# A change to a kernel

A Trainium2 kernel in Tile for eight cores. Each change is traced through the code before it is run; then its result is given, and at the end why.

## The inputs

From the reference program:

~~~python
kernel_name = 'mk_decoder_preln_d1_seqx_r8_b1c0e4'
~~~

The reference program's inputs, by name, type and shape, before any split over the cores:

~~~text
x: bfloat16 [16, 128, 256]
ctx_2048: bfloat16 [16, 128, 256]
L0_attn_W_qkv: bfloat16 [256, 768]
L0_attn_b_qkv: bfloat16 [768]
L0_attn_W_out: bfloat16 [256, 256]
L0_attn_b_out: bfloat16 [256]
L0_xattn_Wh: bfloat16 [2, 128, 128]
L0_xattn_wg_w: bfloat16 [256, 256]
L0_xattn_wo_w: bfloat16 [256, 256]
L0_xattn_gn_gamma: bfloat16 [256]
L0_xattn_gn_beta: bfloat16 [256]
L0_ffn_W_up: bfloat16 [256, 256]
L0_ffn_W_down: bfloat16 [256, 256]
L0_ffn_W_gate: bfloat16 [8, 256]
L0_ffn_W_expert: bfloat16 [256, 256]
~~~

## The kernel

This version passes the check below.

~~~python
import numpy as np
import ml_dtypes
from concourse import bass, mybir
from concourse.libnrt import PhysicalAddress, logical_to_physical_core_id
from concourse.kernels.custom_comms.operand import get_peer_info
BF = mybir.dt.bfloat16
F32 = mybir.dt.float32
ALU = mybir.AluOpType
ACTF = mybir.ActivationFunctionType
AX = mybir.AxisListType
N_CORES = 8
NEG = -1e30
def input_shard_spec():
    quad = ("core_b", "hbm")
    return {"x": (quad, "core_a", None), "ctx_2048": (quad, None, None)}
def _constants():
    p = np.arange(128)
    k = np.arange(64)
    ident = np.eye(128)
    mask = np.where(k[None, :] <= (p % 64)[:, None], 0.0, NEG)
    par = np.stack([(p // 16) % 2 == 0, (p // 16) % 2 == 1], axis=1).astype(np.float64)
    blob = np.concatenate([ident, -ident, mask, par], axis=1).astype(ml_dtypes.bfloat16)
    gam = 1.0 - 2.0 ** (-5.0 - np.arange(2, dtype=np.float64))
    idx = np.arange(128, dtype=np.float64)
    expo = idx[None, :] - idx[:, None]
    D = np.where(expo[None] <= 0, gam[:, None, None] ** expo[None], 0.0)
    Dn = D / np.sqrt(D.sum(axis=-1))[:, None, :] / np.sqrt(128.0)
    per = [Dn[:, 64 * w : 64 * w + 64, :].reshape(128, 128) for w in range(2)]
    dn = np.concatenate([per[r // 4] for r in range(N_CORES)], axis=0).astype(np.float32)
    return blob, np.ascontiguousarray(dn)
def _pa(arm, logical):
    at = PhysicalAddress.from_phys(logical_to_physical_core_id(logical))
    return PhysicalAddress(arm.pa.node_id, at.rid, at.pnc)
def _bc(ap, n):
    return ap.unsqueeze(2).to_broadcast([ap.shape[0], ap.shape[1], n])
def _bm(ap, n):
    return ap.unsqueeze(1).to_broadcast([ap.shape[0], n, ap.shape[1]])
def kernel(tc, ins, outs):
    nc = tc.nc
    out = outs[0]
    blob, dn = _constants()
    c_blob = nc.inline_tensor(blob, name="c_blob")
    c_dn = nc.inline_tensor(dn, name="c_dn")
    V, A, P, T, S = nc.vector, nc.scalar, nc.gpsimd, nc.tensor, nc.sync
    ET = mybir.EngineType
    with tc.sbuf_pool(name="sb", bufs=1) as sb, tc.psum_pool(name="psr", bufs=8) as psr:
        def bank(name, cols=512, dt=F32):
            return psr.tile([128, cols], dt, name=name, tag="r")
        def tbank(name):
            return bank(name, 1024, BF)
        def sbt(name, shape, dt=BF):
            return sb.tile(shape, dt, name=name)
        def mm(o, l, r, start=False):
            T.matmul(o, lhsT=l, rhs=r, start=start, stop=True, skip_group_check=True)
        def w_tile(key):
            return sbt(key, [128, 2, 256])
        def w_load(eng, w, key):
            eng.dma_start(out=w[:, :, 0:256], in_=ins[key].rearrange("(k p) n -> p k n", p=128))
        x = sbt("x", [128, 2, 256])
        cst = sbt("cst", [128, 322])
        ident, negid, mask = cst[:, 0:128], cst[:, 128:256], cst[:, 256:320]
        wqkv = sbt("wqkv", [128, 2, 768])
        brow = sbt("brow", [128, 256])
        ctx = sbt("ctx", [128, 4, 256])
        wh = sbt("wh", [128, 2, 128])
        wout, wo, wg = w_tile("L0_attn_W_out"), w_tile("L0_xattn_wo_w"), w_tile("L0_xattn_wg_w")
        wup, wdn = w_tile("L0_ffn_W_up"), w_tile("L0_ffn_W_down")
        wex = sbt("wex", [128, 2, 256])
        wgt = sbt("wgt", [128, 2, 8])
        wgate = sbt("wgate", [128, 256])
        rows = sbt("rows", [128, 768])
        rows2 = sbt("rows2", [128, 128])
        bvb = sbt("bvb", [128, 2])
        vcf = sbt("vcf", [128, 4], F32)
        dnt = sbt("dnt", [128, 128], F32)
        ones = sbt("ones", [128, 512])
        eps = sbt("eps", [128, 2], F32)
        vbd = sbt("vbd", [128, 4, 8, 34])
        parf = sbt("parf", [128, 2], F32)
        ev = sbt("ev", [128, 3, 128])
        fin = sbt("fin", [128, 16, 256])
        bsrc = ins["L0_attn_b_qkv"]
        V.memset(ones[:], 1.0)
        V.memset(rows2[:], 0.0)
        V.memset(wgate[:], 0.0)
        P.memset(rows[:], 0.0)
        P.memset(brow[:], 0.0)
        P.dma_start(out=rows[0:1, :], in_=bsrc[:].unsqueeze(0))
        P.dma_start(out=brow[0:1, :], in_=ins["L0_attn_b_out"][:].unsqueeze(0))
        qkv_src = ins["L0_attn_W_qkv"].rearrange("(k p) n -> p k n", p=128)
        xv = ins["x"].rearrange("(t b) s f -> t (b s) f", b=2)
        S.dma_start(out=x[:, 0, :], in_=xv[0])
        A.dma_start(out=x[:, 1, :], in_=xv[1])
        S.dma_start(out=cst[:], in_=c_blob[:, :])
        S.dma_start(out=wqkv[:, :, 0:512], in_=qkv_src[:, :, 0:512])
        S.dma_start(out=wqkv[:, :, 512:768], in_=qkv_src[:, :, 512:768])
        w_load(S, wout, "L0_attn_W_out")
        S.dma_start(out=ctx[:], in_=ins["ctx_2048"].rearrange("b p f -> p b f"))
        S.dma_start(out=wh[:], in_=ins["L0_xattn_Wh"].rearrange("h d e -> d h e"))
        w_load(S, wo, "L0_xattn_wo_w")
        S.dma_start(out=rows2[0:2, :], in_=ins["L0_xattn_gn_gamma"].rearrange("(c p) -> c p", p=128))
        S.dma_start(out=rows2[2:4, :], in_=ins["L0_xattn_gn_beta"].rearrange("(c p) -> c p", p=128))
        w_load(S, wup, "L0_ffn_W_up")
        w_load(S, wdn, "L0_ffn_W_down")
        w_load(S, wg, "L0_xattn_wg_w")
        S.dma_start(out=wgate[0:8, :], in_=ins["L0_ffn_W_gate"][:, :])
        w_load(S, wex, "L0_ffn_W_expert")
        pid = nc.sync.partition_id()
        S.dma_start(out=dnt[:], in_=c_dn[bass.ds(pid * 128, 128), :])
        P.memset(fin[:], 0.0)
        with (
            tc.collective(replica_groups=[list(range(N_CORES))], shared_outs=[ev[:], fin[:]], sems=5) as cc,
            tc.manual_schedule(engines={ET.PE, ET.Activation, ET.DVE, ET.Pool}),
        ):
            A.preload_act_table_set("natural_log_exp_and_others")
            V.memset(eps[:, 0:1], 1e-5)
            V.memset(eps[:, 1:2], 1e-3)
            V.memset(vbd[:], 0.0)
            V.memset(vbd[0:64, :, :, 16:17], 1.0)
            V.memset(vbd[64:128, :, :, 33:34], 1.0)
            def warm(n, dep=None):
                wb = bank("warm")
                for _ in range(n):
                    l = ones[:, 0:128] if dep is None else dep
                    mm(wb[:], l, ones[:], True)
            warm(5)
            def rsqrt(o, var, e, scale=1.0):
                A.activation(out=o, in_=var, func=ACTF.Ln, bias=eps[:, e : e + 1], scale=scale)
                A.activation(out=o, in_=o, func=ACTF.Exp, scale=-0.5)
            def stats(src):
                st = sb.tile([128, 6], F32, name="st", tag="st", bufs=4)
                V.bn_stats(out=st[:], in_=src)
                mv = sb.tile([128, 2], F32, name="mv", tag="mv", bufs=4)
                V.bn_aggr(out=mv[:], in_=st[:])
                return mv
            def std(mv):
                rs = sb.tile([128, 1], F32, name="rs", tag="rs", bufs=4)
                rsqrt(rs[:], mv[:, 1:2], 0)
                return rs
            def norm(dst, src, mv, rs):
                V.tensor_scalar(out=dst, in0=src, scalar1=mv[:, 0:1], scalar2=rs[:], op0=ALU.subtract, op1=ALU.mult)
            def tr2(src, name):
                ps = tbank(name)
                for k in range(2):
                    T.transpose(ps[:, 128 * k : 128 * k + 128], src[:, 128 * k : 128 * k + 128], ident)
                return ps[:, 0:256].rearrange("p (k n) -> p k n", k=2)
            xn = [sbt(f"xn{t}", [128, 256]) for t in range(2)]
            xnt = sbt("xnt", [128, 2, 256])
            mv0 = stats(x[:, 0, :])
            rs0 = std(mv0)
            mv1 = stats(x[:, 1, :])
            rs1 = std(mv1)
            norm(xn[0][:], x[:, 0, :], mv0, rs0)
            norm(xn[1][:], x[:, 1, :], mv1, rs1)
            ss = [bank(f"S{j}") for j in range(4)]
            def mask_add(j, start=False):
                mm(ss[j][:].rearrange("p (g n) -> p g n", g=8), ident, _bm(mask, 8), start)
            mask_add(0, True)
            mask_add(1, True)
            wjk = sbt("wjk", [128, 256])
            wsum = sbt("wsum", [128, 4], F32)
            nwm = sbt("nwm", [128, 4], F32)
            woutc = sbt("woutc", [128, 2, 256])
            sel = sbt("sel", [128, 64])
            def row_sums(w_, c):
                for k in range(2):
                    A.activation(out=wjk[:], in_=w_[:, k, :], func=ACTF.Copy, accum_out=wsum[:, c + k : c + k + 1])
                P.tensor_scalar(out=nwm[:, c : c + 2], in0=wsum[:, c : c + 2], scalar1=-1.0 / 256, scalar2=1.0, op0=ALU.mult, op1=ALU.mult)
            row_sums(wout, 0)
            for k in range(2):
                P.tensor_scalar(out=woutc[:, k, :], in0=wout[:, k, :], scalar1=nwm[:, k : k + 1], scalar2=1.0, op0=ALU.add, op1=ALU.mult)
            P.tensor_tensor(out=sel[:], in0=ident[:, 0:64], in1=ident[:, 64:128], op=ALU.add)
            xbc = sbt("xbc", [128, 2, 256])
            brepc = sbt("brepc", [128, 256])
            nb = sbt("nb", [128, 1], F32)
            for t, mv_ in ((0, mv0), (1, mv1)):
                P.tensor_scalar(out=xbc[:, t, :], in0=x[:, t, :], scalar1=mv_[:, 0:1], scalar2=1.0, op0=ALU.subtract, op1=ALU.mult)
            t0 = tr2(xn[0], "xnt0")
            V.tensor_copy(out=xnt[:, :, 0:128], in_=t0)
            t1 = tr2(xn[1], "xnt1")
            V.tensor_copy(out=xnt[:, :, 128:256], in_=t1)
            bps = bank("bps")
            for k in range(2):
                mm(bps[:, k : k + 1], rows[:, 512 + 128 * k : 640 + 128 * k], ones[:, 0:1], k == 0)
            V.tensor_copy(out=bvb[:], in_=bps[:, 0:2])
            V.tensor_copy(out=parf[:], in_=cst[:, 320:322])
            qb = bank("Q")
            for f in range(2):
                mm(qb[:, 256 * f : 256 * f + 256], rows[:, 128 * f : 128 * f + 128], ones[:, 0:256], f == 0)
            qt = [sbt(f"qt{f}", [128, 256]) for f in range(2)]
            kk = sbt("kk", [128, 2, 2, 256])
            kb = [bank(f"K{f}") for f in range(2)]
            for f in range(2):
                for k in range(2):
                    mm(kb[f][:, 0:256], wqkv[:, k, 256 + 128 * f : 384 + 128 * f], xnt[:, k, :], k == 0)
            for f in range(2):
                for k in range(2):
                    mm(qb[:, 256 * f : 256 * f + 256], wqkv[:, k, 128 * f : 128 * f + 128], xnt[:, k, :])
            def k_dve(f, e):
                V.tensor_scalar(out=kk[:, e, f, :], in0=kb[f][:, 0:256], scalar1=parf[:, e : e + 1], scalar2=None, op0=ALU.mult)
            A.activation(out=kk[:, 1, 1, :], in_=kb[1][:, 0:256], func=ACTF.Copy, scale=parf[:, 1:2])
            k_dve(0, 0)
            k_dve(0, 1)
            k_dve(1, 0)
            for f in range(2):
                A.copy(out=qt[f][:], in_=qb[:, 256 * f : 256 * f + 256])
            vps = bank("V")
            wv = wqkv[:, :, 512:768].rearrange("p k (c e d) -> p k c e d", e=2, d=16)
            for g in range(4):
                for k in range(2):
                    for e in range(2):
                        mm(
                            vps[64 * e : 64 * e + 64, 128 * g : 128 * g + 128].rearrange("p (c d) -> p c d", c=8),
                            xnt[:, k, 64 * g : 64 * g + 64],
                            wv[:, k, :, e, :],
                            k == 0,
                        )
            for f in range(2):
                for t in range(2):
                    for j in range(4):
                        for bb in range(2):
                            r = slice(32 * j, 32 * j + 32)
                            c = slice(128 * t + 64 * bb, 128 * t + 64 * bb + 64)
                            g = 128 * (2 * t + f)
                            mm(
                                ss[j][64 * bb : 64 * bb + 64, g : g + 128].rearrange("p (e n) -> p e n", e=2),
                                qt[f][r, c],
                                kk[r, :, f, c],
                                f == 0 and t == 0 and j >= 2,
                            )
            for e in range(2):
                r = slice(64 * e, 64 * e + 64)
                A.copy(out=vbd[r, :, :, 17 * e : 17 * e + 16], in_=vps[r].rearrange("p (g c d) -> p g c d", g=4, c=8))
            es, ets, etp, os_ = [], [], [], []
            def etr(j):
                ps = tbank(f"ET{j}")
                for g in range(4):
                    T.transpose(ps[:, 128 * g : 128 * g + 128], es[j][:, 128 * g : 128 * g + 128], ident)
                etp.append(ps)
            def eev(j):
                et = [sb.tile([128, 256], BF, name=f"et{t}", tag="et", bufs=8) for t in range(2)]
                for t in range(2):
                    V.tensor_copy(out=et[t][:], in_=etp[j][:, 256 * t : 256 * t + 256])
                ets.append(et)
            def pv(j, t):
                for f in range(2):
                    for bb in range(2):
                        pr = 4 * f + j
                        mm(
                            os_[t][64 * bb : 64 * bb + 64, 34 * pr : 34 * pr + 34],
                            ets[j][t][:, 128 * f + 64 * bb : 128 * f + 64 * bb + 64],
                            vbd[:, 2 * t + bb, pr, :],
                            True,
                        )
            for j in (2, 3):
                mask_add(j)
            cps = tbank("cps")
            for i in range(8):
                T.transpose(cps[:, 128 * i : 128 * i + 128], ctx[:, i // 2, 128 * (i % 2) : 128 * (i % 2) + 128], ident)
            xb = [bank(f"xb{t}") for t in range(2)]
            xbv = [xb[t][:, 0:256] for t in range(2)]
            brep = sbt("brep", [128, 256])
            def seed(t):
                mm(xbv[t], ident, x[:, t, :], True)
                mm(xbv[t], ident, brep[:])
            def soft_max(j):
                m = sb.tile([128, 8], BF, name="m", tag="m", bufs=4)
                sv = ss[j][:].rearrange("p (g n) -> p g n", g=8)
                V.tensor_reduce(out=m[:], in_=sv, op=ALU.max, axis=AX.X)
                mm(sv, negid, _bc(m[:], 64))
            def soft_exp(j):
                e = sb.tile([128, 512], BF, name="e", tag="e", bufs=4)
                A.activation(out=e[:], in_=ss[j][:], func=ACTF.Exp, scale=0.25)
                es.append(e)
            row_sums(wo, 2)
            soft_max(0)
            soft_exp(0)
            sps = xb[1][:, 256:512]
            mm(sps, ones[:, 0:128], brow[:], True)
            for k in range(2):
                mm(sps, bvb[:, k : k + 1].to_broadcast([128, 128]), wout[:, k, :])
            soft_max(1)
            soft_exp(1)
            wps = tbank("whT")
            T.transpose(wps[:, 0:128], rows2[:, :], ident)
            for h in range(2):
                T.transpose(wps[:, 128 + 128 * h : 256 + 128 * h], wh[:, h, :], ident)
            soft_max(2)
            soft_exp(2)
            etr(0)
            soft_max(3)
            soft_exp(3)
            wht = sbt("wht", [128, 2, 128])
            V.tensor_copy(out=wht[:], in_=wps[:, 128:384].rearrange("p (h n) -> p h n", h=2))
            V.tensor_copy(out=vcf[:], in_=wps[:, 0:4])
            etr(1)
            gps = xb[0][:, 256:512]
            wrp = xb[1][:, 0:2]
            for h in range(2):
                mm(gps[:, 128 * h : 128 * h + 128], wht[:, h, :], wht[:, h, :], h == 0)
                mm(wrp[:, h : h + 1], wht[:, h, :], ones[:, 0:1], h == 0)
            eev(0)
            etr(2)
            eev(1)
            etr(3)
            eev(2)
            eev(3)
            ctxt = sbt("ctxt", [128, 4, 2, 128])
            cpv = cps[:].rearrange("p (b h n) -> p b h n", b=4, h=2)
            gm = sbt("gm", [128, 2, 128])
            bsum = sbt("bsum", [128, 1], F32)
            A.activation(out=brep[:], in_=sps, func=ACTF.Copy, accum_out=bsum[:])
            A.copy(out=gm[:], in_=gps[:, 0:256].rearrange("p (h n) -> p h n", h=2))
            wr = sbt("wr", [128, 2])
            A.activation(out=wr[:], in_=wrp[:, 0:2], func=ACTF.Copy, scale=-1.0 / 256)
            for i in range(2):
                A.copy(out=ctxt[:, 2 * i : 2 * i + 2], in_=cpv[:, 2 * i : 2 * i + 2])
            os_ += [bank(f"O{t}") for t in range(2)]
            for j in range(4):
                for t in range(2):
                    pv(j, t)
            for t in range(2):
                seed(t)
            P.tensor_scalar(out=nb[:], in0=bsum[:], scalar1=-1.0 / 256, scalar2=1.0, op0=ALU.mult, op1=ALU.mult)
            P.tensor_scalar(out=brepc[:], in0=brep[:], scalar1=nb[:], scalar2=1.0, op0=ALU.add, op1=ALU.mult)
            for t in range(2):
                P.tensor_tensor(out=xbc[:, t, :], in0=xbc[:, t, :], in1=brepc[:], op=ALU.add)
            wgc, wbc, wgo, wbo = [sbt(n, [128, 2, 256]) for n in ("wgc", "wbc", "wgo", "wbo")]
            for w_, c0, cen in ((wbc, 2, True), (wgc, 0, True), (wbo, 2, False), (wgo, 0, False)):
                for k in range(2):
                    sc = vcf[:, c0 + k : c0 + k + 1]
                    if cen:
                        P.tensor_scalar(out=w_[:, k, :], in0=wo[:, k, :], scalar1=nwm[:, 2 + k : 3 + k], scalar2=sc, op0=ALU.add, op1=ALU.mult)
                    else:
                        P.tensor_scalar(out=w_[:, k, :], in0=wo[:, k, :], scalar1=sc, scalar2=1.0, op0=ALU.mult, op1=ALU.mult)
            at = [sbt(f"at{t}", [128, 256]) for t in range(2)]
            att = [sbt(f"att{t}", [128, 2, 128]) for t in range(2)]
            ovs = [os_[t][:, 0:272].rearrange("p (h d) -> p h d", h=16) for t in range(2)]
            rsum = [sbt(f"rsum{t}", [128, 16], F32) for t in range(2)]
            hps = [bank(f"H{h}") for h in range(2)]
            hh = [sbt(f"hh{h}", [128, 4, 128]) for h in range(2)]
            for t in range(2):
                V.reciprocal(out=rsum[t][:], in_=ovs[t][:, :, 16])
            for t in range(2):
                V.tensor_tensor(
                    out=at[t][:].rearrange("p (h d) -> p h d", h=16), in0=ovs[t][:, :, 0:16], in1=_bc(rsum[t][:], 16), op=ALU.mult
                )
            def hmm(h):
                mm(hps[h][:].rearrange("p (b n) -> p b n", b=4), gm[:, h, :], ctxt[:, :, h, :], True)
                A.copy(out=hh[h][:], in_=hps[h][:].rearrange("p (b n) -> p b n", b=4))
            hmm(0)
            x1v = []
            def x1_seed(t):
                x1v.append(bank(f"x1{t}")[:, 0:256].rearrange("p (k n) -> p k n", k=2))
                for k in range(2):
                    mm(x1v[t][:, k, :], xbc[:, t, 128 * k : 128 * k + 128], ident, k == 0)
            V.tensor_copy(out=att[0][:], in_=tr2(at[0], "att0"))
            x1_seed(0)
            V.tensor_copy(out=att[1][:], in_=tr2(at[1], "att1"))
            hmm(1)
            x1t = [sbt(f"x1t{t}", [128, 2, 128]) for t in range(2)]
            for t in range(2):
                for k in range(2):
                    mm(xbv[t], att[t][:, k, :], wout[:, k, :])
                if t == 1:
                    x1_seed(1)
                for k in range(2):
                    for k2 in range(2):
                        mm(x1v[t][:, k, :], woutc[:, k2, 128 * k : 128 * k + 128], att[t][:, k2, :])
            pt = [sbt(f"pt{t}", [128, 2, 128]) for t in range(2)]
            ptp = [bank(f"pt{t}") for t in range(2)]
            def scores(t):
                for h in range(2):
                    for bb in range(2):
                        mm(ptp[t][64 * bb : 64 * bb + 64, 128 * h : 128 * h + 128], x1t[t][:, h, 64 * bb : 64 * bb + 64], hh[h][:, 2 * t + bb, :], True)
            dgs = [sbt(f"dgs{t}", [128, 64]) for t in range(2)]
            dg = [sbt(f"dg{t}", [128, 128]) for t in range(2)]
            mv, rs = [None, None], [None, None]
            mv[0] = stats(xbv[0])
            A.copy(out=x1t[0][:], in_=x1v[0])
            scores(0)
            rs[0] = sb.tile([128, 1], F32, name="rs", tag="rs", bufs=4)
            rs[1] = sb.tile([128, 1], F32, name="rs", tag="rs", bufs=4)
            A.activation(out=rs[0][:], in_=mv[0][:, 1:2], func=ACTF.Ln, bias=eps[:, 0:1])
            mv[1] = stats(xbv[1])
            A.copy(out=x1t[1][:], in_=x1v[1])
            wupt = sbt("wupt", [128, 2, 256])
            wdnt = sbt("wdnt", [128, 2, 256])
            def wtr(src):
                wps = tbank("wT")
                for kd in range(2):
                    for ob in range(2):
                        c = 256 * kd + 128 * ob
                        T.transpose(wps[:, c : c + 128], src[:, ob, 128 * kd : 128 * kd + 128], ident)
                return wps[:, 0:512].rearrange("p (k n) -> p k n", k=2)
            wdn_ps = wtr(wdn)
            scores(1)
            A.activation(out=rs[0][:], in_=rs[0][:], func=ACTF.Exp, scale=-0.5)
            rsqrt(rs[1][:], mv[1][:, 1:2], 0)
            V.tensor_copy(out=pt[0][:], in_=ptp[0][:, 0:256].rearrange("p (h n) -> p h n", h=2))
            A.copy(out=pt[1][:], in_=ptp[1][:, 0:256].rearrange("p (h n) -> p h n", h=2))
            for t in range(2):
                V.tensor_scalar(out=dgs[t][:], in0=sel[:], scalar1=rs[t][:], scalar2=None, op0=ALU.mult)
            vw = sbt("vw", [128, 4, 2, 128])
            vb = sbt("vb", [128, 8])
            vbp = ptp[0][:, 256:264]
            def v_mm(b2):
                p_ = bank(f"vw{b2}")
                for b in (2 * b2, 2 * b2 + 1):
                    for h in range(2):
                        i = 2 * (b % 2) + h
                        mm(p_[:, 128 * i : 128 * i + 128], ctxt[:, b, h, :], wh[:, h, :], True)
                        mm(vbp[:, 2 * b + h : 2 * b + h + 1], ctxt[:, b, h, :], wr[:, h : h + 1], True)
                return p_[:].rearrange("p (b h n) -> p b h n", b=2, h=2)
            vw0p = v_mm(0)
            A.copy(out=vw[:, 0:2], in_=vw0p)
            A.copy(out=wdnt[:], in_=wdn_ps)
            pp = bank("pp")
            for t in range(2):
                if t == 1:
                    gt_ps = tbank("gT")
                    for kd in range(2):
                        T.transpose(gt_ps[:, 128 * kd : 128 * kd + 128], wgate[:, 128 * kd : 128 * kd + 128], ident)
                for h in range(2):
                    mm(pp[64 * h : 64 * h + 64, 0:128], dgs[t][:], pt[t][:, h, :], t == 0)
            for t in range(2):
                V.tensor_scalar(out=dg[t][:], in0=ident, scalar1=rs[t][:], scalar2=None, op0=ALU.mult)
            pm = sbt("pm", [128, 128])
            V.tensor_tensor(out=pm[:], in0=pp[:, 0:128], in1=dnt[:], op=ALU.mult)
            for arm in tc.SwitchCoreId([ET.Pool], n=128):
                base = arm.logical - arm.logical % N_CORES
                rank = arm.logical % N_CORES
                q, w = rank % 4, rank // 4
                for d in (2, 1, 3):
                    peer = get_peer_info(arm.pa, _pa(arm, base + (q + d) % 4 + 4 * w))
                    cc.remote_dma(
                        ev[:, d - 1, :],
                        pm[:],
                        remote_sem=cc.sems[0],
                        pid=peer.peer_pid,
                        routing_id=peer.peer_routing_id,
                        dma_engine_mask=peer.peer_dma_mask,
                    )
                froms = [get_peer_info(_pa(arm, base + (q - d) % 4 + 4 * w), arm.pa) for d in (1, 2, 3)]
                cc.wait_inc(cc.sems[0], sum(f.peer_dma_mask.bit_count() for f in froms), acquire=[ev[:]])
            V.tensor_copy(out=wgt[:], in_=gt_ps[:, 0:256].rearrange("p (k n) -> p k n", k=2)[:, :, 0:8])
            rg = sbt("rg", [128, 2, 256])
            gps = bank("gate")
            def gate(eb):
                for t in range(2):
                    for k in range(2):
                        c = 256 * eb + 128 * t
                        mm(gps[:, c : c + 128], wg[:, k, 128 * eb : 128 * eb + 128], x1t[t][:, k, :], eb == 0 and t == 0 and k == 0)
            gate(0)
            rbp = bank("rb")
            rb2 = sbt("rb2", [128, 256], F32)
            for t in range(2):
                mm(rbp[:, 128 * t : 128 * t + 128], ones[:, 0:128], dg[t][:], t == 0)
            gate(1)
            V.tensor_copy(out=rb2[:], in_=rbp[:, 0:256])
            V.scalar_tensor_tensor(
                out=rg[:], in0=gps[:].rearrange("p (k n) -> p k n", k=2), scalar=0.0, in1=_bm(rb2[:], 2), op0=ALU.max, op1=ALU.mult
            )
            vw1p = v_mm(1)
            V.tensor_copy(out=vb[:], in_=vbp)
            A.copy(out=vw[:, 2:4], in_=vw1p)
            xcp = bank("xcp")
            xcv = xcp[:].rearrange("p (t k n) -> p t k n", t=2, k=2)
            for t in range(2):
                mm(xcv[:, t, :, :], ident, x1t[t][:], t == 0)
            ps = bank("A")
            mm(ps[:, 0:128], pm[:], ident, True)
            V.tensor_copy(out=wupt[:], in_=wtr(wup))
            for r in range(3):
                mm(ps[:, 0:128], ev[:, r, :], ident)
            aabs = sbt("aabs", [128, 128])
            amat = sbt("amat", [128, 2, 64])
            A.activation(out=aabs[:], in_=ps[:, 0:128], func=ACTF.Abs)
            V.tensor_scalar(out=amat[:].rearrange("p h n -> p (h n)"), in0=aabs[:], scalar1=1.0, scalar2=None, op0=ALU.max)
            xct = sbt("xct", [128, 2, 2, 128])
            rgv = rg[:].rearrange("p e (t n) -> p e t n", t=2)
            for k in range(2):
                for eb in range(2):
                    mm(xcv[:, :, k, :], wbc[:, eb, 128 * k : 128 * k + 128], rgv[:, eb, :, :])
            V.tensor_copy(out=xct[:], in_=xcv)
            def res_beta(t):
                for eb in range(2):
                    mm(xbv[t], rg[:, eb, 128 * t : 128 * t + 128], wbo[:, eb, :])
            ot = [[bank(f"ot{t}{eb}") for eb in range(2)] for t in range(2)]
            for t in range(2):
                for eb in range(2):
                    for bb in range(2):
                        b = 2 * t + bb
                        o = ot[t][eb][:, 64 * bb : 64 * bb + 64]
                        mm(o, vw[:, b, eb, :], amat[:, eb, :], bb == 0)
                        for h in range(2):
                            mm(o, vb[:, 2 * b + h : 2 * b + h + 1].to_broadcast([128, 128]), amat[:, h, :])
            z = [sbt(f"z{t}", [128, 2, 128]) for t in range(2)]
            zr = [sbt(f"zr{t}", [128, 2, 128]) for t in range(2)]
            sq = [sbt(f"sq{t}", [128, 2, 128]) for t in range(2)]
            rb = [sbt(f"rb{t}", [128, 128], F32) for t in range(2)]
            rt = [sbt(f"rt{t}", [128, 2, 128]) for t in range(2)]
            jk = sbt("jk", [128, 256])
            v3 = sbt("v3", [128, 2], F32)
            r3 = sbt("r3", [128, 2], F32)
            ru = [sbt(f"ru{t}", [128, 2, 128]) for t in range(2)]
            gt = [sbt(f"gt{t}", [128, 16], F32) for t in range(2)]
            y = [sbt(f"y{t}", [128, 256], F32) for t in range(2)]
            res = [sbt(f"res{t}", [128, 256]) for t in range(2)]
            x3 = [sbt(f"x3{t}", [128, 256], F32) for t in range(2)]
            vp = []
            def square(t, eb):
                o = ot[t][eb][:, 0:128]
                A.activation(out=sq[t][:, eb, :], in_=o, func=ACTF.Square)
                V.tensor_tensor(out=z[t][:, eb, :], in0=o, in1=rg[:, eb, 128 * t : 128 * t + 128], op=ALU.mult)
            def var(t):
                vp.append(bank(f"var{t}")[:, 0:128])
                for eb in range(2):
                    mm(vp[t], ones[:, 0:128], sq[t][:, eb, :], eb == 0)
                rsqrt(rb[t][:], vp[t], 1, 1.0 / 256)
            def proj(t):
                p3v.append(bank(f"p3{t}")[:, 0:256].rearrange("p (k n) -> p k n", k=2))
                for eb in range(2):
                    for k in range(2):
                        mm(p3v[t][:, k, :], wgc[:, eb, 128 * k : 128 * k + 128], z[t][:, eb, :], eb == 0 and k == 0)
            def res_ret(t):
                for eb in range(2):
                    mm(xbv[t], zr[t][:, eb, :], wgo[:, eb, :])
            for t in range(2):
                for eb in range(2):
                    square(t, eb)
            ups, exs, lgs, upv, xcb, p3v = [], [], [], [], [], []
            def new_up(t):
                ups.append(bank(f"up{t}"))
                upv.append(ups[t][:, 0:256].rearrange("p (k n) -> p k n", k=2))
            def new_ex(t):
                exs.append(bank(f"ex{t}"))
                lgs.append(exs[t][:, 256:272])
            def new_cen(t):
                xcb.append(bank(f"xcb{t}"))
            def lg(t, v):
                for k in range(2):
                    mm(lgs[t][:, 0:8], v[:, k, :], wgt[:, k, :])
            def up(t, v, start=False):
                for ob in range(2):
                    for k in range(2):
                        mm(ups[t][:, 128 * ob : 128 * ob + 128], wupt[:, k, 128 * ob : 128 * ob + 128], v[:, k, :], start and ob == 0 and k == 0)
            def ex(t, v, start=False):
                for k in range(2):
                    mm(exs[t][:, 0:256], v[:, k, :], wex[:, k, :], start and k == 0)
            def cen(t, v, start=False):
                for k in range(2):
                    mm(xcb[t][:, 128 * k : 128 * k + 128], v[:, k, :], ident, start and k == 0)
            xc = [xct[:, t, :, :] for t in range(2)]
            var(0)
            new_up(0)
            up(0, xc[0], True)
            proj(0)
            var(1)
            new_cen(0)
            cen(0, xc[0], True)
            proj(1)
            new_ex(0)
            ex(0, xc[0], True)
            lg(0, xc[0])
            x3t1 = sbt("x3t1", [128, 2, 128])
            rbv = [_bm(rb[t][:], 2) for t in range(2)]
            for t in range(2):
                V.tensor_tensor(out=rt[t][:], in0=p3v[t], in1=rbv[t], op=ALU.mult)
                P.tensor_tensor(out=zr[t][:], in0=z[t][:], in1=rbv[t], op=ALU.mult)
            def exp3(t):
                A.activation(out=r3[:, t : t + 1], in_=r3[:, t : t + 1], func=ACTF.Exp, scale=-0.5)
            def down(t):
                for ob in range(2):
                    mm(ups[t][:, 256:512], ru[t][:, ob, :], wdnt[:, ob, :])
            def gate_m(t):
                V.max(out=gt[t][:, 0:8], in_=lgs[t][:, 0:8])
            def gate_s(t):
                g = gt[t]
                V.tensor_scalar(out=g[:, 8:10], in0=g[:, 0:2], scalar1=g[:, 0:1], scalar2=None, op0=ALU.subtract)
            def gate_e(t):
                g = gt[t]
                A.activation(out=g[:, 13:15], in_=g[:, 8:10], func=ACTF.Exp, scale=r3[:, t : t + 1], accum_out=g[:, 10:11])
            def gate_r(t):
                V.reciprocal(out=gt[t][:, 11:12], in_=gt[t][:, 10:11])
            def gate_c(t):
                g = gt[t]
                V.scalar_tensor_tensor(
                    out=g[:, 12:13], in0=g[:, 10:11], scalar=g[:, 11:12], in1=r3[:, t : t + 1], op0=ALU.mult, op1=ALU.mult
                )
            def add_down(t):
                V.scalar_tensor_tensor(out=y[t][:], in0=ups[t][:, 256:512], scalar=r3[:, t : t + 1], in1=x3[t][:], op0=ALU.mult, op1=ALU.add)
            def add_ex(t):
                V.scalar_tensor_tensor(out=res[t][:], in0=exs[t][:, 0:256], scalar=gt[t][:, 12:13], in1=y[t][:], op0=ALU.mult, op1=ALU.add)
            cen(0, rt[0])
            lg(0, rt[0])
            up(0, rt[0])
            res_beta(0)
            res_ret(0)
            new_cen(1)
            new_up(1)
            new_ex(1)
            def square3(t):
                A.activation(out=jk[:], in_=xcb[t][:, 0:256], func=ACTF.Square, accum_out=v3[:, t : t + 1])
            def ln3(t):
                A.activation(out=r3[:, t : t + 1], in_=v3[:, t : t + 1], func=ACTF.Ln, bias=eps[:, 0:1], scale=1.0 / 256)
            square3(0)
            gate_m(0)
            V.tensor_tensor(out=x3t1[:], in0=rt[1][:], in1=xc[1], op=ALU.add)
            V.tensor_scalar(out=ru[0][:], in0=upv[0], scalar1=0.0, scalar2=None, op0=ALU.max)
            gate_s(0)
            V.tensor_copy(out=x3[0][:], in_=xbv[0])
            cen(1, x3t1, True)
            up(1, x3t1, True)
            down(0)
            for k in range(2):
                mm(lgs[1][:, 0:8], x3t1[:, k, :], wgt[:, k, :], k == 0)
            ex(0, rt[0])
            res_beta(1)
            res_ret(1)
            ln3(0)
            exp3(0)
            gate_e(0)
            square3(1)
            A.activation(out=ru[1][:], in_=upv[1], func=ACTF.Relu)
            ln3(1)
            exp3(1)
            A.copy(out=x3[1][:], in_=xbv[1])
            gate_r(0)
            add_down(0)
            gate_m(1)
            gate_c(0)
            gate_s(1)
            add_ex(0)
            down(1)
            ex(1, x3t1)
            gate_e(1)
            add_down(1)
            gate_r(1)
            gate_c(1)
            add_ex(1)
            for arm in tc.SwitchCoreId([ET.Pool], n=128):
                base = arm.logical - arm.logical % N_CORES
                rank = arm.logical % N_CORES
                root = _pa(arm, base)
                peer = get_peer_info(arm.pa, root)
                q, w = rank % 4, rank // 4
                for t in range(2):
                    for bb in range(2):
                        cc.remote_dma(
                            fin[64 * w : 64 * w + 64, 4 * q + 2 * t + bb, :],
                            res[t][64 * bb : 64 * bb + 64, :],
                            remote_sem=cc.sems[1 + 2 * t + bb],
                            pid=peer.peer_pid,
                            routing_id=peer.peer_routing_id,
                            dma_engine_mask=peer.peer_dma_mask,
                        )
                if rank == 0:
                    counts = [get_peer_info(_pa(arm, base + r), root).peer_dma_mask.bit_count() for r in range(N_CORES)]
                    fv = fin[:].rearrange("p (q b) f -> b p q f", q=4)
                    for i in range(4):
                        cc.wait_inc(cc.sems[1 + i], sum(counts), acquire=[fv[i]])
        ov = out.rearrange("(q b) s f -> b s q f", b=4)
        fv = fin[:].rearrange("p (q b) f -> b p q f", q=4)
        for i in range(4):
            S.dma_start(out=ov[i], in_=fv[i])
~~~

## The check

Each version is built for the chip and then run in the instruction-level simulator with its race detector on. The run must end, and the outputs must be finite and agree with the reference within bounds. A version can fail by a data race, a semaphore race, a deadlock, NaN or inf, wrong values, a read of memory that it has not written, or a refusal by the build. The simulator fills memory that was never written with NaN and refuses most reads of bytes that still belong to an earlier tile. Tile gives a tile its slot at its first write; tiles of one tag take their slots in the order in which the code first writes them, while other ready work may be reordered; a deadlock over slots is found when the kernel is built.

## Change 1, to the kernel above

~~~diff
--- before.py
+++ after.py
@@ -417,10 +417,6 @@
             A.copy(out=wdnt[:], in_=wdn_ps)
             pp = bank("pp")
             for t in range(2):
-                if t == 1:
-                    gt_ps = tbank("gT")
-                    for kd in range(2):
-                        T.transpose(gt_ps[:, 128 * kd : 128 * kd + 128], wgate[:, 128 * kd : 128 * kd + 128], ident)
                 for h in range(2):
                     mm(pp[64 * h : 64 * h + 64, 0:128], dgs[t][:], pt[t][:, h, :], t == 0)
             for t in range(2):
@@ -443,7 +439,6 @@
                     )
                 froms = [get_peer_info(_pa(arm, base + (q - d) % 4 + 4 * w), arm.pa) for d in (1, 2, 3)]
                 cc.wait_inc(cc.sems[0], sum(f.peer_dma_mask.bit_count() for f in froms), acquire=[ev[:]])
-            V.tensor_copy(out=wgt[:], in_=gt_ps[:, 0:256].rearrange("p (k n) -> p k n", k=2)[:, :, 0:8])
             rg = sbt("rg", [128, 2, 256])
             gps = bank("gate")
             def gate(eb):
@@ -470,9 +465,13 @@
                 mm(xcv[:, t, :, :], ident, x1t[t][:], t == 0)
             ps = bank("A")
             mm(ps[:, 0:128], pm[:], ident, True)
-            V.tensor_copy(out=wupt[:], in_=wtr(wup))
+            gt_ps = tbank("gT")
+            for kd in range(2):
+                T.transpose(gt_ps[:, 128 * kd : 128 * kd + 128], wgate[:, 128 * kd : 128 * kd + 128], ident)
+            V.tensor_copy(out=wgt[:], in_=gt_ps[:, 0:256].rearrange("p (k n) -> p k n", k=2)[:, :, 0:8])
             for r in range(3):
                 mm(ps[:, 0:128], ev[:, r, :], ident)
+            V.tensor_copy(out=wupt[:], in_=wtr(wup))
             aabs = sbt("aabs", [128, 128])
             amat = sbt("amat", [128, 2, 64])
             A.activation(out=aabs[:], in_=ps[:, 0:128], func=ACTF.Abs)
@@ -662,5 +661,11 @@
                         cc.wait_inc(cc.sems[1 + i], sum(counts), acquire=[fv[i]])
         ov = out.rearrange("(q b) s f -> b s q f", b=4)
         fv = fin[:].rearrange("p (q b) f -> b p q f", q=4)
-        for i in range(4):
-            S.dma_start(out=ov[i], in_=fv[i])
+        for t in range(2):
+            for bb in range(2):
+                A.dma_start(out=out[2 * t + bb, 0:64, :], in_=res[t][64 * bb : 64 * bb + 64, :])
+        for t in range(2):
+            for i in (2 * t, 2 * t + 1):
+                S.dma_start(out=ov[i][:, 1:4, :], in_=fv[i][:, 1:4, :])
+            b = slice(2 * t, 2 * t + 2)
+            A.dma_start(out=out[b, 64:128, :].rearrange("b s f -> s b f"), in_=fin[64:128, b, :])
~~~

### Trace

1. Hunks in order.
 - Hunk 1 removes tile `gT` (PSUM tag `r`) and its two transposes of `wgate` from inside the `pp` loop.
 - Hunk 2 removes the Vector copy `gT` -> `wgt` ahead of `rg`.
 - Hunk 3 puts the `gT` transposes and the `wgt` copy after `mm(ps[:, 0:128], pm[:], ident, True)`, and moves the `wupt` copy with `wtr(wup)` behind the three `ev` matmuls.
 - Hunk 4 replaces four output DMAs on `S` by four DMAs from `res` on `A`, four from `fin` on `S` (q = 1..3) and two from `fin[64:128, ...]` on `A`. No semaphore or `wait_inc` changes.

2. Hunk 1, the `pp` group. The loop is now t=0: h=0 writes `pp[0:64]`, h=1 writes `pp[64:128]`, both with start; t=1: both without start. The Trainium skill's PSUM page says start clears written-bits over the bank times the quadrants written. h=0 touches quadrants 0-1 and h=1 touches 2-3, so neither clears the other. The removed transposes were in another bank, so the sums are the same. `gt_ps` is now assigned only in hunk 3; is it read earlier? Its one reader, the `wgt` copy, moved to just behind the new assignment. Closed.

3. Hunk 2, `wgt`. Its readers are `lg(t, v)` and `mm(lgs[1][:, 0:8], x3t1[:, k, :], wgt[:, k, :], k == 0)`. The first call is `lg(0, xc[0])`, after `new_ex(0)`. The new write sits above `aabs`, well ahead of that. The slice is still `[128, 2, 8]` from `[:, :, 0:8]`, and `wgate` was zeroed in full with rows 0:8 loaded, so the transposed columns 0:8 are all written. Closed.

4. Hunk 3, accumulation in bank `A`. Between the start matmul of `pm` and the three accumulating `ev` matmuls there now stand two transposes. A transpose clears the bits of its own bank. Could `gT` share the bank of `ps`? `ps` is still live (read by `aabs`), every tag-`r` tile takes a full bank (1024 bf16 = 2 KiB), and live tiles hold different slots. So bank `A` keeps its bits, and r = 0, 1, 2 add to `pm`. The old text had `wtr(wup)` in that same gap. Closed.

5. Slots of tag `r`, 8 in all. The first-write order changes from vw0, pp, gT, gate, rb, vw1, xcp, A, wT to vw0, pp, gate, rb, vw1, xcp, A, gT, wT. Live tiles in program order:
 - At `pp`: xb0, xb1, pt0 (its columns 256:264 hold `vbp`), pp = 4. wT of `wdn` and vw0 have been read by their `A.copy` lines.
 - `pm` reads pp out. At `gate`: xb0, xb1, pt0, gate = 4; at `rb` = 5.
 - `rb2` and `rg` end rb and gate. At `vw1`: xb0, xb1, pt0, vw1 = 4. The `vb` copy ends pt0, and the `vw[:, 2:4]` copy ends vw1.
 - xcp = 3, A = 4, gT = 5; the `wgt` copy ends gT; wT = 5; the `wupt` copy ends wT.
 - `aabs` ends A and `xct` ends xcp. Four `ot` tiles with xb0, xb1 = 6. The `square` loop ends the ot tiles before var0 and up0.
 - Later, at ex0: xb0, xb1, up0, p30, xcb0, p31, ex0 = 7, as in the old order.
 Every first write can find a slot whose last accessor is earlier in the program, so no slot needs a reader that stands behind it.

6. Engine order around the exchange. TensorE now runs `pm` -> `gT` -> `ev` matmuls -> `wtr(wup)`. Vector runs `vb` -> `wgt` -> `wupt` -> `amat`. Could Vector, held at `wupt` until the `ev` data lands, hold up that data? The sends read `pm`, written by Vector before the first `SwitchCoreId`, and Pool issues them and waits. Nothing Pool does there needs `wgt`, `wupt` or `amat`. All eight cores have finished `pm` by that point of their Vector streams, so no cross-core cycle arises. The `ev` matmuls still follow `acquire=[ev[:]]`. Closed; the move only costs or gains time.

7. `wupt` readers: `up(0, xc[0], True)` comes first, after the `ot` block. The copy still precedes it. `src[:, ob, ...]` of `wup` was loaded at the start. Vector reads a bf16 PSUM tile into bf16 SBUF, and each copy has one PSUM input, which that page allows. Closed.

8. Hunk 4, coverage of `out`. `"(q b) s f -> b s q f"` with b=4 puts batch 4q+b at `ov[b][:, q, :]`, so there are 16 batches of 128 rows.
 - `out[2 * t + bb, 0:64, :]`: batches 0..3, rows 0:64.
 - `ov[i][:, 1:4, :]`, i = 0..3: batches 4q+i with q=1..3, i.e. 4..15, all rows.
 - `out[b, 64:128, :]`, b = 0:2 then 2:4: batches 0..3, rows 64:128.
 All bytes are written once and no two DMAs overlap, so two queues with no order between them cannot race on `out`.

9. Values. In the gather, rank r sends to `fin[64w.., 4q + 2t + bb]`. On the root q=0, w=0, so its own share is `fin[0:64, 2t+bb]` from `res[t][64bb:64bb+64]`. The new direct DMA uses exactly that source: t=0,bb=0 gives batch 0; t=1,bb=1 gives batch 3 from `res[1][64:128]`. Rows 64:128 of batches 0..3 come from rank 4 through `fin[64:128, 0:4]`. Other cores write their own `res` into their own `out`; earlier they wrote fin's zeros there, and the gather names only `base` as root. Correct.

10. Ordering of the sources. Is `res` complete when `A` reads it? `add_ex(t)` writes all 256 columns of 128 partitions, and Tile tracks that write to the DMA read with a semaphore. The remote send also reads `res`; two reads do not conflict, and nothing writes `res` afterwards. For `fin[64:128, 0:2, :]` the read overlaps `fv[0]` and `fv[1]`, for t=1 `fv[2]` and `fv[3]`; each is named in an `acquire` behind the full count of all eight senders, the root included. Does dropping the read of `fin[0:64, 0:4]` leave a count unmet? No: the root still sends there and the counts still include it.

11. Legality. Shapes: [64,256] both sides; [128,3,256] both sides; [64,2,256] both sides after `"b s f -> s b f"`. On the SBUF side dim 0 is partitions and the later dims stay within a row. Both queues are HWDGE, which cannot cast; `res` and `fin` are both bf16, and `fin` already went to `out` on `S` uncast. The name `b` becomes a slice, and no later line uses it as an integer. `A` already issued a DMA for `x`. No space is added.

12. Weighing. No hunk leaves a missing writer, a reused live bank or a changed count. The riskiest new access is the Activation-queue read of `res` outside the collective beside the remote sends; it closes on `add_ex(t)` as the sole writer and on both accesses being reads. Second is the tag-`r` reordering, which stays within eight live banks. The forecast is a pass.

Verdict before the run: it passes the check (chance of passing: 90 in 100).

### Result

The version passed the check.

## Why change 1 passed

A near version read memory that it had not written, or went out of bounds:

~~~text
concourse.bass_interp.WorkerFailure: Worker process crashed during simulation: 1 (exit code 1), 2 (exit code 1), 3 (exit code 1), 4 (exit code 1), 5 (exit code 1), 6 (exit code 1), 7 (exit code 1), 8 (exit code 1)
Worker 1 raised ValueError: res0_1172: access pattern [[16384, 2], [1, 16384]] at element offset 0, with 2-byte elements, spans bytes [0, 32768) of each partition, counted from the tensor's first byte there, but the tensor's bytes there are [0, 512). On trn2 a run past the end does not wrap into the next partition: it lands on whatever is allocated after the tensor in the same one. Keep the access inside the tensor, or allocate one tensor that covers the whole range
[cut]
~~~

From that version to this one:

~~~diff
--- before.py
+++ after.py
@@ -663,5 +663,6 @@
         fv = fin[:].rearrange("p (q b) f -> b p q f", q=4)
         for t in range(2):
-            A.dma_start(out=out[2 * t : 2 * t + 2, 0:64, :], in_=res[t][:].rearrange("(b s) f -> b s f", b=2))
+            for bb in range(2):
+                A.dma_start(out=out[2 * t + bb, 0:64, :], in_=res[t][64 * bb : 64 * bb + 64, :])
         for t in range(2):
             for i in (2 * t, 2 * t + 1):
~~~

The place where this could most easily have broken is the output read of the root's own share from `res`.

`res[t]` is `[128, 256]` bf16, so each partition holds 256 × 2 = 512 bytes. The near version viewed it as `"(b s) f -> b s f"` with b=2. That leaves the outer dim stepping 64 × 256 = 16384 elements, and folds s and f into one run of 16384 elements inside a partition. At 2 bytes that run is 32768 bytes, which is the span the message refuses against [0, 512).

This version loops over `bb` and reads `res[t][64 * bb : 64 * bb + 64, :]`. Dim 0 then steps one row over 64 partitions, and each partition gives its own 256 elements. The message says that a run past the tensor's end does not wrap into the next partition, and the Trainium skill's DMA page gives the rule behind it: partitions come from dim 0 alone.

The new `fin[64:128, b, :]` read keeps that rule, because its rearrange is on the DRAM side. Its arrival is covered by `acquire=[fv[i]]`. `add_ex(t)` is the only writer of `res[t]`. The three families of DMAs write disjoint rows of `out`.

The moved transposes leave `ps` alone, since `gT` has its own bank while `ps` is live. `wgt` and `wupt` are still written before `up(0, xc[0], True)` and `lg(0, xc[0])`.

On a chip. No chip run of this version is shown, and a pass in the simulator leaves that open.

The trace in hindsight. The forecast was right. One clause is false: step 6 says that Pool issues the sends "and waits". By default `cc.wait_inc` executes nothing and holds no engine; it makes this core's later reads and writes of `ev` wait for the count. The conclusion of step 6 stands, since the sends read only `pm`, nothing Pool does there needs `wgt`, `wupt` or `amat`, and the `ev` matmuls still wait for the count. Step 11 decided it: "On the SBUF side dim 0 is partitions and the later dims stay within a row" is exactly what separates this version from the near one. Step 12 ranked the ordering of the `res` read as riskier than its access pattern, though step 11 had already closed the latter. The pass agrees with steps 5, 8, 9 and 10 on slots, coverage, values and arrival. A recount gives the same numbers: five live banks at `gT` and again at the second `wT`, seven at `ex0`, and batches 0 to 3 split at row 64 with 4 to 15 taken whole.

To carry over. When an output DMA is redirected to an SBUF tile whose partitions hold two batches, check that the partitions come from dim 0 of the SBUF operand alone: no later dim steps partitions, and no run goes past the tensor's end in a partition; split by batch into separate DMAs or do the blocking on the DRAM side.
